# A change to a kernel

A Trainium2 kernel in raw Bass. Each change is traced through the code before it is run; then its result is given, and at the end why.

## The inputs

From the reference program:

~~~python
kernel_name = 'mk_lm_tower_d1_tok_ids2048_r4_6b1248'
_drawn_inputs = setup_inputs
def setup_inputs(seed: int=0):
    np.random.seed(seed)
    _w = jnp.asarray
    def _rec_inputs():
        import jax
        import jax.numpy as jnp
        _rk = jax.random.key(seed)
        x = jax.random.randint(jax.random.fold_in(_rk, 1), (4, 1024), 0, 168, jnp.int32)
        return x
    x = _rec_inputs()
    def _L0_tok_setup():
        import jax, jax.numpy as jnp
        import numpy as np
        NUM_SLOTS = 168
        NUM_CATS = 512
        BATCH, SEQ = (128, 200)
        key = jax.random.key(seed)
        k1, k2 = jax.random.split(key)
        inputs_hour = jax.random.randint(k1, (BATCH, SEQ), 0, NUM_SLOTS)
        catid_time_matrix = jax.random.normal(k2, (NUM_SLOTS, NUM_CATS), dtype=jnp.float32)
        return {'inputs_hour': inputs_hour, 'catid_time_matrix': catid_time_matrix}
    _L0_tok_all = _L0_tok_setup()
    _L0_tok_in = {k: v for k, v in _L0_tok_all.items() if k in ('catid_time_matrix',)}
    del _L0_tok_all
    def _L0_attn_setup():
        import jax, jax.numpy as jnp
        import numpy as np
        import math
        NUM_HEADS = 16
        key = jax.random.key(seed)
        ks = jax.random.split(key, 5)
        B, S, D = (2, 512, 512)
        scale = 1.0 / math.sqrt(D)
        return {'x': jax.random.normal(ks[0], (B, S, D), dtype=jnp.float32), 'Wq': jax.random.normal(ks[1], (D, D), dtype=jnp.float32) * scale, 'Wk': jax.random.normal(ks[2], (D, D), dtype=jnp.float32) * scale, 'Wv': jax.random.normal(ks[3], (D, D), dtype=jnp.float32) * scale, 'Wp': jax.random.normal(ks[4], (D, D), dtype=jnp.float32) * scale}
    _L0_attn_all = _L0_attn_setup()
    _L0_attn_in = {k: v for k, v in _L0_attn_all.items() if k in ('Wq', 'Wk', 'Wv', 'Wp')}
    del _L0_attn_all
    def _L0_ffn_setup():
        import jax, jax.numpy as jnp
        import numpy as np
        B, S, D_IN, D_OUT = (4, 512, 512, 512)
        EPS = 1e-10
        key = jax.random.key(seed)
        kx, kw, kb = jax.random.split(key, 3)
        x = jax.random.normal(kx, (B, S, D_IN), dtype=jnp.float32)
        weight = jax.random.normal(kw, (D_OUT, D_IN), dtype=jnp.float32) * 0.02
        bias = jax.random.normal(kb, (D_OUT,), dtype=jnp.float32) * 0.02
        return {'x': x, 'weight': weight, 'bias': bias}
    _L0_ffn_all = _L0_ffn_setup()
    _L0_ffn_in = {k: v for k, v in _L0_ffn_all.items() if k in ('weight', 'bias')}
    del _L0_ffn_all
    return {'x': x, 'L0_tok_catid_time_matrix': _L0_tok_in['catid_time_matrix'], 'L0_attn_Wq': _L0_attn_in['Wq'], 'L0_attn_Wk': _L0_attn_in['Wk'], 'L0_attn_Wv': _L0_attn_in['Wv'], 'L0_attn_Wp': _L0_attn_in['Wp'], 'L0_ffn_weight': _L0_ffn_in['weight'], 'L0_ffn_bias': _L0_ffn_in['bias']}
def setup_inputs(seed=0):
    import zlib
    import numpy as np
    out = dict(_drawn_inputs(seed))
    spreads = {}
    factors = {}
    for name, (base, spread) in spreads.items():
        noise = np.random.default_rng([zlib.crc32(name.encode()), seed]).standard_normal(out[name].shape)
        drawn = base * np.exp(spread * noise) if base else spread * noise
        out[name] = jnp.asarray(drawn.astype(out[name].dtype))
    for name, factor in factors.items():
        out[name] = (out[name] * factor).astype(out[name].dtype)
    return out
~~~

## The kernel

This version passes the check below. Parts that the changes do not touch are left out, as marked.

~~~python
from contextlib import ExitStack
import concourse.bass as bass
from concourse import mybir
ALU = mybir.AluOpType
ACT = mybir.ActivationFunctionType
AX = mybir.AxisListType
F32 = mybir.dt.float32
F16 = mybir.dt.float16
BF16 = mybir.dt.bfloat16
I32 = mybir.dt.int32
U32 = mybir.dt.uint32
ABSMAX = bass.bass_isa.ReduceOp.absmax
RADD = bass.bass_isa.ReduceOp.add
P = 128
LN_EPS = 1e-5
QUANT_EPS = 1e-10
NEG = -1e30
EXPONENT = 0x7F800000
X_SCALE = 1024.0
def lm_tower_kernel(nc, ids, table, wq_t, wk_t, wv_t, wp_t, wf_t, bias, out, probs_dram):
    B, S = ids.shape
    T, D = table.shape
    H = 16
    HD = D // H
    TB = T - P
    NT = B * S // P
    TPB = S // P
    PAIRS = NT // 2
    KC = D // P
    HG = 3
    NG = -(-H // HG)
    SLOTS = 2 * NG
    UH = 4
    GU = H // UH
    heads = [list(range(HG * g, min(HG * g + HG, H))) for g in range(NG)]
# ... lines 36 to 53 stand in the diff
    with ctx:
        def sb(name, shape, dt):
            return ctx.enter_context(nc.sbuf_tensor(name, shape, dt))
        def sem(name):
            return ctx.enter_context(nc.semaphore(name))
# ... lines 59 to 61 left out
        wq = sb("wq", [P, KC, D], F32)
        wk = sb("wk", [P, KC, D], F32)
        wv = sb("wv", [P, KC, D], F32)
        wp = sb("wp", [P, KC, D], F32)
        wf = sb("wf", [P, KC, D], F32)
        ids_row = sb("ids_row", [P, B * S], I32)
        ids_col = sb("ids_col", [P, NT], I32)
        bias_b = sb("bias_b", [P, D], F32)
        id_free = sb("id_free", [P, T], F32)
        id_part = sb("id_part", [P, 2], F32)
        ident = sb("ident", [P, P], F32)
        ident16 = sb("ident16", [P, P], BF16)
        tri = sb("tri", [P, P], F16)
        ones16 = sb("ones16", [P, P], F16)
# ... lines 76 to 86 left out
        amax = sb("amax", [P, 4, 2], F32)
        gmax = sb("gmax", [P, 4, 2], F32)
        kmax = sb("kmax", [P, 4], F32)
        kmag = sb("kmag", [P, 4], F32)
        power = sb("power", [P, 4], F32)
        upinv = sb("upinv", [P, 4], F32)
        up = sb("up", [P, 4], F32)
        down = sb("down", [P, 2], F32)
        downs = sb("downs", [P, 2], F32)
        qs = sb("qs", [P, 2, D], F32)
        qstack = sb("qstack", [P, 2, H, 2, HD], F16)
        ks = sb("ks", [P, KC, T], F32)
        khi = sb("khi", [P, KC, T], F16)
# ... lines 100 to 104 left out
        wp_s = wq
        packed = ids_row[:].bitcast(F16).rearrange("p (w c n) -> p w c n", w=4, c=KC)
        wp_hi, wp_lo, wneg, wtern = (packed[:, i] for i in range(4))
        wabs = sb("wabs", [P, 1], F32)
        wsum = sb("wsum", [P, 1], F32)
        thr = sb("thr", [P, 4], F32)
        oh_row = sb("oh_row", [P, 2, B * S], F16)
        oh_col = sb("oh_col", [P, B, TPB, T], F16)
# ... lines 113 to 122 stand in the diff
        WC = sb("WC", [P, NW, HG * T], F32)
        WT = sb("WT", [P, NWT, 4, P], F32)
        rden = sb("rden", [P, 2, H], F32)
        o32 = wk[:, 0:2, :]
        parts = oh_sum[:].rearrange("p b c t -> p (b c t)")[:, 0:8 * D].rearrange(
            "p (w s c i) -> p w s c i", w=4, s=2, c=KC)
        o_hi, o_lo, x_hi, x_lo = (parts[:, i] for i in range(4))
# ... lines 130 to 139 left out
        sc = [pb("sc0"), pb("sc1")]
        ring = [pb("ring0"), pb("ring1")]
        av = [pb("av0"), pb("av1")]
        tl = [pb("tl0"), pb("tl1")]
        s_tbl, s_ids_row, s_ids_col, s_bias = sem("tbl_in"), sem("ids_row_in"), sem("ids_col_in"), sem("bias_in")
        s_wq, s_wk, s_wv, s_wp, s_wf = (sem(f"w{n}_in") for n in "qkvpf")
# ... lines 146 to 152 stand in the diff
        s_wps, s_wphi, s_wplo = (sem(n) for n in ("wps_set", "wphi_set", "wplo_set"))
# ... lines 154 to 163 stand in the diff
        s_pid, s_prow, s_store = sem("prow_id_set"), [sem("prow_in0"), sem("prow_in1")], [sem("stored0"), sem("stored1")]
        probs_rows = probs_dram
        out_rows = out.rearrange("b (n p) d -> (b n p) d", p=P)
        ids_flat = ids.rearrange("b s -> (b s)")
        def known(p):
            return p.__class__ is int
        def group_behind(p, j, lag):
            back = (j - lag) // SLOTS
            q, jj = p + back, (j - lag) % SLOTS
            if known(p) and not 0 <= q < PAIRS:
                return None
            return q, jj
        def tile_behind(p, j, at):
            if (j - at) % NG:
                return None
            d = (j - at) // NG
            q, s = p + d // 2, d % 2
            if known(p) and not 0 <= q < PAIRS:
                return None
            return q, s
        def gkey(p, j, more=0):
            return p * SLOTS + (j + more)
        def nkey(p, s, more=0):
            return p * 2 + (s + more)
# ... lines 188 to 195 stand in the diff
        POOL_SLOTS = [jj for jj in range(SLOTS) if not by_dve(jj)]
        def wait_weighted(eng, q, jj):
            if by_dve(jj):
                eng.wait_ge(s_wdve, (q * len(DVE_SLOTS) + (DVE_SLOTS.index(jj) + 1)) * 2)
            else:
                eng.wait_ge(s_wpool, (q * len(POOL_SLOTS) + (POOL_SLOTS.index(jj) + 1)) * 2)
# ... lines 202 to 223 left out
        def weight(eng, ops, q, jj, c, done):
# ... lines 225 to 231 left out
            ops.tensor_tensor(wide, w[:, :, 0:P], c[:, :, 0:P].to_broadcast([P, n, P]), ALU.mult).then_inc(done, 1)
            ops.tensor_tensor(rest, w[:, :, P:T], c[:, :, P:T].to_broadcast([P, n, TB]), ALU.mult).then_inc(done, 1)
        block = ctx.enter_context(nc.Block())
        @block.sync
        def _(sp):
            sp.dma_start(tbl[:, 0, :], table[0:P, :]).then_inc(s_tbl, 16)
# ... lines 238 to 249 stand in the diff
                    sp.dma_start(kstack[HD * r:HD * r + HD, a::4, :], khi[HD * a:HD * a + HD, :, :]).then_inc(s_kst, 16)
            sp.wait_ge(s_klo, 1)
            for r in (2, 3):
                for a in range(4):
                    sp.dma_start(kstack[HD * r:HD * r + HD, a::4, :], klo[HD * a:HD * a + HD, :, :]).then_inc(s_kst, 16)
            sp.wait_ge(s_vb, 2)
            sp.wait_ge(s_zero, 2)
# ... lines 257 to 287 left out
        def _(pool):
# ... lines 289 to 313 left out
            def fetch(s):
                nc.gpsimd.indirect_dma_start(
                    prow[:, s, :], None, probs_rows[:, :],
                    bass.IndirectOffsetOnAxis(prow_id[:, s:s + 1].bitcast(U32), 0)).then_inc(s_prow[s], 16)
            for s in range(2):
                fetch_ids(0, s)
            pool.wait_ge(s_pdram, 32)
# ... lines 321 to 329 stand in the diff
            pool.wait_ge(s_bias, 16)
            def body(p):
                for j in range(SLOTS):
                    if (t := group_behind(p, j, LW)) is not None and not by_dve(j - LW):
                        q, jj = t
# ... lines 335 to 341 stand in the diff
                        nc.gpsimd.tensor_tensor(rstd[:, s:s + 1], vs[:, s:s + 1], neg_half[:, 0:1],
                                                ALU.pow).then_inc(s_rstd, 1)
                    if (t := tile_behind(p, j, B_AT)) is not None:
                        q, s = t
                        more = not known(q) or q < PAIRS - 1
                        pool.wait_ge(s_h2, nkey(q, s, 1))
# ... lines 348 to 355 left out
            for p in range(PEELED):
                body(p)
            with pool.Fori(PEELED, PAIRS - 1) as p:
                body(p)
            body(PAIRS - 1)
            body(PAIRS)
# ... lines 362 to 370 stand in the diff
                                     accum_out=esum[0:n, c:c + 1]).then_inc(s_exp0, 1)
            for half in range(2):
# ... lines 373 to 403 stand in the diff
                        q, jj = t
                        act.wait_ge(s_ring_in, ring_index(p, "t", j) + 1)
                        wait(act, s_av, gkey(q, jj, 1 - NWT))
                        used = (HG + 1 if len(heads[jj % NG]) == HG else 2) * P
                        nc.scalar.copy(WT[:, jj % NWT, 0:used // P, :], bank_at(p, "t", j)[:, 0:used].rearrange(
                            "p (a i) -> p a i", i=P)).then_inc(s_ring_out, 1)
                    if not known(p) or p < PAIRS - 1:
# ... lines 411 to 414 left out
                    if group_behind(p, j, 0) is not None:
                        n = len(heads[j % NG])
                        act.wait_ge(s_nb, gkey(p, j, 1))
                        if not known(p) or gkey(p, j) >= NW:
# ... lines 419 to 426 stand in the diff
                        wait(act, s_h, nkey(q, s, -1))
                        nc.scalar.copy(o_hi[:, s], tl[s][:].rearrange("p (c i) -> p c i", c=KC)).then_inc(s_ohi, 1)
                    if (t := tile_behind(p, j, XT_AT)) is not None:
                        q, s = t
                        act.wait_ge(s_xt, nkey(q, s, 1))
                        wait(act, s_y, nkey(q, s, -1))
                        nc.scalar.copy(x_hi[:, s], tl[s][:].rearrange("p (c i) -> p c i", c=KC)).then_inc(s_xhi, 1)
# ... lines 434 to 441 left out
        def _(dve):
            dve.wait_ge(s_tbl, 32)
            for c, n in ((0, P), (1, TB)):
                nc.vector.tensor_reduce(nmax[0:n, c:c + 1], tbl[0:n, c, :], AX.X, ALU.max,
                                        negate=True).then_inc(s_nmax, 1)
            for c, n in ((0, P), (1, TB)):
# ... lines 448 to 450 left out
                nc.vector.tensor_scalar(probs[0:n, c, :], probs[0:n, c, :], rsum[0:n, c:c + 1], None,
                                        ALU.mult).then_inc(s_probs, 1)
            for c, n in ((0, P), (1, TB)):
                dve.wait_ge(s_probs, c + 1)
                nc.vector.bn_stats(st0[0:n, c, :], probs[0:n, c, :]).then_inc(s_st0, 1)
                dve.wait_ge(s_st0, 2 * c + 1)
                nc.vector.bn_aggr(mv0[0:n, c, :], st0[0:n, c, :]).then_inc(s_st0, 1)
                dve.wait_ge(s_st0, 2 * c + 2)
# ... lines 459 to 472 stand in the diff
                nc.vector.tensor_tensor(oh_sum[:, :, c, :], oh_sum[:, :, c - 1, :], oh_col[:, :, c - 1, :],
                                        ALU.add).then_inc(s_ohsum, 1)
            dve.wait_ge(s_ids_row, 16)
            for c in range(2):
                nc.vector.tensor_scalar(oh_row[:, c, :], ids_row[:], id_part[:, c:c + 1], None,
                                        ALU.is_equal).then_inc(s_ohrow, 1)
            dve.wait_ge(s_zero, 1)
            for c in range(2):
                dve.wait_ge(s_k_ps, c + 1)
                nc.vector.tensor_reduce(amax[:, 1, c:c + 1], av[c][:, 0:2 * T], AX.X, ALU.max,
                                        apply_absolute_value=True).then_inc(s_amax, 1)
            for c, n in ((0, P), (1, TB)):
# ... lines 485 to 512 stand in the diff
            for c in range(2):
                nc.vector.tensor_scalar(ks[:, 2 * c:2 * c + 2, :].rearrange("p c t -> p (c t)"), av[c][:, 0:2 * T],
                                        up[:, 1:2], None, ALU.mult).then_inc(s_ks, 1)
            for kc, n in ((0, P), (1, TB)):
                dve.wait_ge(s_qs, kc + 1)
                dve.wait_ge(s_qhi, kc + 1)
                nc.vector.tensor_tensor(qstack[0:n, kc, :, 1, :], qs[0:n, kc, :].rearrange("p (h d) -> p h d", h=H),
                                        qstack[0:n, kc, :, 0, :], ALU.subtract).then_inc(s_qlo, 1)
# ... lines 521 to 526 stand in the diff
            nc.vector.tensor_scalar(v_a[:, :, 0:HD], ring[0][:].rearrange("p (h d) -> p h d", h=H), up[:, 2:3],
# ... lines 528 to 576 stand in the diff
                            wait_weighted(dve, q, jj)
                        nc.vector.tensor_copy(count_now[:, j // NG:j // NG + 1, :],
                                              count[:, bass.ds(p * 2 + j // NG, 1), :]).then_inc(s_now, 1)
                    if (t := group_behind(p, j, LW)) is not None and by_dve(j - LW):
                        q, jj = t
                        weight(dve, nc.vector, q, jj, count[:, bass.ds(q * 2 + jj // NG, 1), :], s_wdve)
                    for b, (h0, h1) in enumerate(((0, HB0), (HB0, H))):
                        if (t := tile_behind(p, j, O_AT[b])) is not None:
                            q, s = t
                            last = NG // 2 - 1 if b == 0 else NG - 1
                            dve.wait_ge(s_av, gkey(q, NG * s + last, 1))
                            a = av[b][:, 0:(h1 - h0) * V1].rearrange("p (h d) -> p h d", d=V1)
                            nc.vector.reciprocal(rden[:, s, h0:h1].unsqueeze(2), a[:, :, HD:V1]).then_inc(s_rden, 1)
                            dve.wait_ge(s_rden, nkey(q, s) * 2 + (b + 1))
                            wait(dve, s_ot, nkey(q, s, -1))
# ... lines 592 to 604 stand in the diff
                        dve.wait_ge(s_st, nkey(q, s, 1))
                        nc.vector.bn_aggr(mv[:, s, :], st[:, s, :]).then_inc(s_mv, 1)
                        dve.wait_ge(s_mv, nkey(q, s, 1))
                        wait(dve, s_rstd, nkey(q, s, -1))
                        nc.vector.tensor_scalar(vs[:, s:s + 1], mv[:, s, 1:2], LN_EPS, X_SCALE ** -2, ALU.add,
                                                ALU.mult).then_inc(s_vs, 1)
                    if (t := tile_behind(p, j, XN_AT)) is not None:
# ... lines 612 to 616 left out
                    if (t := tile_behind(p, j, XL_AT)) is not None:
# ... lines 618 to 620 left out
                        nc.vector.tensor_tensor(x_lo[:, s], tl[s][:].rearrange("p (c i) -> p c i", c=KC), x_hi[:, s],
                                                ALU.subtract).then_inc(s_xlo, 1)
                    if (t := tile_behind(p, j, OUT_AT)) is not None:
                        q, s = t
                        dve.wait_ge(s_y, nkey(q, s, 1))
                        dve.wait_ge(s_h2b, nkey(q, s, 1))
                        wait(dve, s_store[s], q * 16)
                        nc.vector.scalar_tensor_tensor(out=y[:, s, :], in0=tl[s][:], scalar=thr[:, 3:4],
# ... lines 629 to 634 stand in the diff
            body(PAIRS)
            body(PAIRS + 1)
        @block.tensor
        def _(pe):
            pe.wait_ge(s_const, 10)
            pe.wait_ge(s_lnt, 2)
            for half in range(2):
                for c in range(2):
                    cc = 2 * half + c
                    nc.tensor.transpose(tl[half][:, c * T:c * T + P], lnt[:, 0, cc * P:cc * P + P], ident[:])
# ... lines 645 to 650 stand in the diff
                for c in range(KC):
                    mm = nc.tensor.matmul(av[g // 2][:, (g % 2) * T:(g % 2) * T + T], wk[:, c, g * P:g * P + P],
                                          lnt_t[:, c, :], start=(c == 0), stop=(c == KC - 1), skip_group_check=True)
                if g % 2:
                    mm.then_inc(s_k_ps, 1)
            for w, loaded, banks, made in ((wq, s_wq, sc, s_q_ps), (wv, s_wv, ring, s_v_ps)):
                pe.wait_ge(loaded, 16)
                for kc, (t0, n) in enumerate(((0, P), (P, TB))):
# ... lines 659 to 678 stand in the diff
                        rhs = oh_row[:, kc, bass.ds(pair * (2 * P), 2 * P)]
                        mm = nc.tensor.matmul(bank[:, v * 2 * P:(v + 1) * 2 * P],
                                              qstack[:, kc, UH * u + 2 * v:UH * u + 2 * v + 2, :, :].rearrange(
                                                  "p h r d -> p (h r d)"), rhs, start=(kc == 0), stop=(kc == 1))
                mm.then_inc(s_ring_in, 1)
            pe.wait_ge(s_ohrow, 2)
            pe.wait_ge(s_qlo, 2)
            pe.wait_ge(s_qhi, 2)
            pe.wait_ge(s_zero, 3)
            pe.wait_ge(s_va, 2)
            for u in range(GU):
# ... lines 690 to 696 stand in the diff
                s, g = j // NG, j % NG
                n = len(heads[g])
# ... lines 699 to 709 stand in the diff
                n = len(heads[jj % NG])
                e = ring_index(p, "t", j)
                pe.wait_ge(s_ring_out, e - 1)
                wait_weighted(pe, q, jj)
                bank, w = bank_at(p, "t", j), WC[:, jj % NW, :]
                for a in range(n):
                    nc.tensor.transpose(bank[:, a * P:a * P + P], w[:, a * P:a * P + P], ident[:])
# ... lines 717 to 732 left out
            def turn(src, s):
                for c in range(KC):
                    mm = nc.tensor.transpose(tl[s][:, c * P:c * P + P], src[:, s, c * P:c * P + P], ident[:])
# ... lines 736 to 813 left out
~~~

## The check

Each version is built for the chip and then run in the instruction-level simulator with its race detector on. The run must end, and the outputs must be finite and agree with the reference within bounds. A version can fail by a data race, a semaphore race, a deadlock, NaN or inf, wrong values, a read of memory that it has not written, or a refusal by the build. The simulator fills memory that was never written with NaN and refuses most reads of bytes that still belong to an earlier tile.

## Change 1, to the kernel above

~~~diff
--- before.py
+++ after.py
@@ -36,18 +36,23 @@
     HB0 = HG * (NG // 2)
     V1 = HD + 1
     LW, LT, LA = 1, 3, 4
-    O_AT = (LA + NG // 2, LA + NG)
+    O_AT = (LA + NG - 1, LA + NG + 1)
     OT_AT = O_AT[1] + 1
     OL_AT = OT_AT + 1
-    H_AT = {OL_AT: range(0, 4), OL_AT + 1: range(4, 8), OL_AT + 2: range(8, 12)}
+    H_AT = {OL_AT + 1: range(0, 6), OL_AT + 2: range(6, 12)}
     N_AT = OL_AT + 3
-    XN_AT = N_AT + 1
+    ST_AT = N_AT + 1
+    XN_AT = ST_AT + 1
     XT_AT = XN_AT + 1
-    XL_AT = XT_AT + 2
-    Y_AT = {XL_AT + 1: range(0, 3), XL_AT + 2: range(3, 8)}
+    XL_AT = XT_AT + 1
+    Y_AT = {XL_AT + 1: range(0, 2), XL_AT + 2: range(2, 8)}
     B_AT = XL_AT + 1
     OUT_AT = XL_AT + 3
-    BY_DVE = (1,)
+    BY_DVE = (5,)
+    WP_AT, WF_AT = (0, 6), (0, 8)
+    MASK_AT = ((1, 0), (1, 2), (2, 0))
+    COUNTS_AHEAD = 12
+    G_AT = (7, 10, 11, 11)
     PEELED = 3
     INV_SQRT = float(HD) ** -0.5
     ctx = ExitStack()
@@ -113,10 +118,10 @@
         oh_sum = sb("oh_sum", [P, B, TPB, T], F16)
         count = sb("count", [P, NT, T], F32)
         mask = sb("mask", [P, NT, T], BF16)
+        mask_now = sb("mask_now", [P, 2, T], BF16)
         NW, NWT = 3, 3
         qx = sb("qx", [P, GU, 2, 2 * P], F16)
         q4 = sb("q4", [P, H, 2 * P], F16)
-        gm = sb("gm", [P, 4, HG], F32)
         nb = sb("nb", [P, 4, HG], F32)
         count_now = sb("count_now", [P, 2, T], F32)
         W = sb("W", [P, NW, HG, T], F32)
@@ -146,7 +151,7 @@
         s_const, s_zero, s_nmax, s_exp0, s_rsum = (sem(n) for n in ("const_set", "zero_set", "nmax_set", "exp0_done", "rsum_set"))
         s_probs, s_pdram, s_st0, s_var0, s_rstd0, s_lnt = (sem(n) for n in ("probs_set", "probs_stored", "st0_set", "var0_set", "rstd0_set", "lnt_set"))
         s_lntt_ps, s_lntt, s_q_ps, s_k_ps, s_v_ps = (sem(n) for n in ("lntT_psum", "lntT_set", "q_psum", "k_psum", "v_psum"))
-        s_amax, s_gmax, s_kmax, s_up, s_down = (sem(n) for n in ("amax_set", "gmax_set", "kmax_set", "up_set", "down_set"))
+        s_amax, s_gmax, s_kmax, s_up, s_downs, s_down = (sem(n) for n in ("amax_set", "gmax_set", "kmax_set", "up_set", "downs_set", "down_set"))
         s_qs, s_qhi, s_qlo = (sem(n) for n in ("qs_set", "qhi_set", "qlo_set"))
         s_ks, s_khi, s_klo, s_kst = (sem(n) for n in ("ks_set", "khi_set", "klo_set", "kstack_in"))
         s_va, s_vb, s_vrest = (sem(n) for n in ("va_set", "vb_set", "vrest_in"))
@@ -154,10 +159,10 @@
         s_wabs, s_wsum, s_thr, s_wneg, s_wtern = (sem(n) for n in ("wabs_set", "wsum_set", "thr_set", "wneg_set", "wtern_set"))
         s_ohrow, s_ohcol, s_ohsum, s_cnt_ps, s_cnt, s_mask = (sem(n) for n in ("ohrow_set", "ohcol_set", "ohsum_set", "count_psum", "count_set", "mask_set"))
         s_ring_in, s_ring_out = sem("ring_filled"), sem("ring_evacuated")
-        s_score, s_gm, s_nb, s_e = (sem(n) for n in ("scores_ready", "max_ready", "shift_ready", "exp_ready"))
+        s_score, s_nb, s_e = (sem(n) for n in ("scores_ready", "shift_ready", "exp_ready"))
         s_wpool, s_wdve = sem("weighted_by_pool"), sem("weighted_by_dve")
         s_q4 = [sem(f"q4_in{u}") for u in range(GU)]
-        s_av, s_now = sem("attended"), sem("count_now_set")
+        s_av, s_now, s_mnow = sem("attended"), sem("count_now_set"), sem("mask_now_set")
         s_rden, s_o, s_ot, s_ohi, s_olo = (sem(n) for n in ("rden_set", "o_ready", "oT_psum", "ohi_ready", "olo_ready"))
         s_h, s_h2, s_st, s_mv, s_vs, s_rstd, s_h2b = (sem(n) for n in ("h_psum", "h2_ready", "stats_ready", "meanvar_ready", "varscaled", "rstd_ready", "h2b_ready"))
         s_xn, s_xt, s_xhi, s_xlo, s_y, s_out = (sem(n) for n in ("xn_ready", "xT_psum", "xhi_ready", "xlo_ready", "y_psum", "out_ready"))
@@ -188,8 +193,9 @@
         def wait(eng, s, value):
             if not known(value) or value > 0:
                 eng.wait_ge(s, value)
+        assert all(G_AT[u] > NG + (UH * u + UH - 1) // HG - 1 for u in range(GU))
         def units_after(j):
-            return [u for u in range(GU) if (UH * u + UH - 1) // HG == j - NG]
+            return [u for u in range(GU) if G_AT[u] == j]
         def by_dve(jj):
             return jj % NG in BY_DVE
         DVE_SLOTS = [jj for jj in range(SLOTS) if by_dve(jj)]
@@ -238,12 +244,15 @@
             sp.dma_start(tbl[0:TB, 1, :], table[P:T, :]).then_inc(s_tbl, 16)
             sp.dma_start(ids_col[:], ids_flat.rearrange("(n p) -> p n", p=P), allow_slow_non_contiguous=True).then_inc(s_ids_col, 16)
             sp.dma_start(wk[:], wk_t.rearrange("(c p) n -> p c n", p=P)).then_inc(s_wk, 16)
+            sp.dma_start(ids_row[:], ids_flat.rearrange("(a n) -> a n", a=1).to_broadcast([P, B * S])).then_inc(s_ids_row, 16)
+            sp.dma_start(wq[:], wq_t.rearrange("(c p) n -> p c n", p=P)).then_inc(s_wq, 16)
             sp.dma_start(wv[:], wv_t.rearrange("(c p) n -> p c n", p=P)).then_inc(s_wv, 16)
-            sp.dma_start(wf[:], wf_t.rearrange("(c p) n -> p c n", p=P)).then_inc(s_wf, 16)
-            sp.dma_start(bias_b[:], bias.rearrange("(a d) -> a d", a=1).to_broadcast([P, D])).then_inc(s_bias, 16)
             sp.wait_ge(s_probs, 2)
             sp.dma_start(probs_rows[0:P, :], probs[:, 0, :]).then_inc(s_pdram, 16)
             sp.dma_start(probs_rows[P:T, :], probs[0:TB, 1, :]).then_inc(s_pdram, 16)
+            sp.dma_start(wp[:], wp_t.rearrange("(c p) n -> p c n", p=P)).then_inc(s_wp, 16)
+            sp.dma_start(wf[:], wf_t.rearrange("(c p) n -> p c n", p=P)).then_inc(s_wf, 16)
+            sp.dma_start(bias_b[:], bias.rearrange("(a d) -> a d", a=1).to_broadcast([P, D])).then_inc(s_bias, 16)
             sp.wait_ge(s_khi, 1)
             for r in (0, 1):
                 for a in range(4):
@@ -321,9 +330,10 @@
             pool.wait_ge(s_pid, 2)
             for s in range(2):
                 fetch(s)
-            pool.wait_ge(s_amax, 7)
-            nc.gpsimd.partition_all_reduce(gmax[:].rearrange("p a b -> p (a b)"),
-                                           amax[:].rearrange("p a b -> p (a b)"), P, ABSMAX).then_inc(s_gmax, 1)
+            for i, (w0, w1) in enumerate(((0, 2), (2, 4))):
+                pool.wait_ge(s_amax, (4, 7)[i])
+                nc.gpsimd.partition_all_reduce(gmax[:, w0:w1, :].rearrange("p a b -> p (a b)"),
+                                               amax[:, w0:w1, :].rearrange("p a b -> p (a b)"), P, ABSMAX).then_inc(s_gmax, 1)
             pool.wait_ge(s_wabs, 1)
             nc.gpsimd.partition_all_reduce(wsum[:], wabs[:], P, RADD).then_inc(s_wsum, 1)
             pool.wait_ge(s_cnt, NT)
@@ -335,7 +345,7 @@
                         if jj % NG == 0:
                             pool.wait_ge(s_now, nkey(q, jj // NG, 1))
                         weight(pool, nc.gpsimd, q, jj, count_now[:, jj // NG:jj // NG + 1, :], s_wpool)
-                    if (t := tile_behind(p, j, N_AT)) is not None:
+                    if (t := tile_behind(p, j, ST_AT)) is not None:
                         q, s = t
                         pool.wait_ge(s_vs, nkey(q, s, 1))
                         wait(pool, s_xn, nkey(q, s, -1))
@@ -362,9 +372,6 @@
             body(PAIRS + 1)
         @block.scalar
         def _(act):
-            act.dma_start(ids_row[:], ids_flat.rearrange("(a n) -> a n", a=1).to_broadcast([P, B * S])).then_inc(s_ids_row, 16)
-            act.dma_start(wq[:], wq_t.rearrange("(c p) n -> p c n", p=P)).then_inc(s_wq, 16)
-            act.dma_start(wp[:], wp_t.rearrange("(c p) n -> p c n", p=P)).then_inc(s_wp, 16)
             for c, n in ((0, P), (1, TB)):
                 act.wait_ge(s_nmax, c + 1)
                 nc.scalar.activation(probs[0:n, c, :], tbl[0:n, c, :], ACT.Exp, bias=nmax[0:n, c:c + 1],
@@ -373,31 +380,30 @@
                 act.wait_ge(s_lntt_ps, half + 1)
                 nc.scalar.copy(lnt_t[:, 2 * half:2 * half + 2, :],
                                tl[half][:, 0:2 * T].rearrange("p (c t) -> p c t", t=T)).then_inc(s_lntt, 1)
-            for c in range(TPB):
-                for b2 in range(2):
-                    e = 2 * c + b2
-                    act.wait_ge(s_cnt_ps, e + 1)
-                    for b in range(2):
-                        nc.scalar.copy(count[:, (2 * b2 + b) * TPB + c, :],
-                                       tl[e % 2][:, b * T:b * T + T]).then_inc(s_cnt, 1)
-                if c == 0:
-                    act.wait_ge(s_zero, 3)
-                    for kc, n in ((0, P), (1, TB)):
-                        act.wait_ge(s_qs, kc + 1)
-                        src = qs[0:n, kc, :].rearrange("p (h d) -> p h d", h=H)
-                        nc.scalar.copy(qstack[0:n, kc, :, 0, :], src).then_inc(s_qhi, 1)
-                    act.wait_ge(s_ks, 2)
-                    nc.scalar.copy(khi[:], ks[:]).then_inc(s_khi, 1)
+            def evacuate_counts(e):
+                act.wait_ge(s_cnt_ps, e + 1)
+                for b in range(2):
+                    nc.scalar.copy(count[:, (2 * (e % 2) + b) * TPB + e // 2, :],
+                                   tl[e % 2][:, b * T:b * T + T]).then_inc(s_cnt, 1)
+            for e in range(COUNTS_AHEAD):
+                evacuate_counts(e)
+            act.wait_ge(s_zero, 3)
+            for kc, n in ((0, P), (1, TB)):
+                act.wait_ge(s_qs, kc + 1)
+                src = qs[0:n, kc, :].rearrange("p (h d) -> p h d", h=H)
+                nc.scalar.copy(qstack[0:n, kc, :, 0, :], src).then_inc(s_qhi, 1)
+            act.wait_ge(s_ks, 2)
+            nc.scalar.copy(khi[:], ks[:]).then_inc(s_khi, 1)
+            for e in range(COUNTS_AHEAD, 2 * TPB):
+                evacuate_counts(e)
             def evacuate_gather(u, bank):
                 nc.scalar.copy(qx[:, u, :, :], bank[:].rearrange("p (v i) -> p v i", v=2)).then_inc(s_ring_out, 1)
             for u in range(GU):
                 act.wait_ge(s_ring_in, u + 1)
                 evacuate_gather(u, ring[u % 2])
-            act.wait_ge(s_wps, 1)
-            nc.scalar.copy(wp_hi, wp_s[:]).then_inc(s_wphi, 1)
-            act.wait_ge(s_down, 1)
-            unscale = act.alloc_register("unscale")
-            act.reg_load(unscale, down[0:1, 0:1].bitcast(I32))
+            act.wait_ge(s_wf, 16)
+            nc.scalar.activation(ids_row[:, 0:KC * D].bitcast(F32), wf[:].rearrange("p c n -> p (c n)"), ACT.Abs,
+                                 accum_out=wabs[:]).then_inc(s_wabs, 1)
             def body(p):
                 for j in range(SLOTS):
                     if (t := group_behind(p, j, LT)) is not None:
@@ -419,8 +425,11 @@
                             wait_weighted(act, p + (j - NW) // SLOTS, (j - NW) % SLOTS)
                         for a in range(n):
                             ex = nc.scalar.activation(W[:, j % NW, a, :], sc[j % 2][:, a * T:a * T + T], ACT.Exp,
-                                                      bias=nb[:, j % 4, a:a + 1], scale=unscale)
+                                                      bias=nb[:, j % 4, a:a + 1], scale=-1.0)
                         ex.then_inc(s_e, 1)
+                    if known(p) and (p, j) == WP_AT:
+                        act.wait_ge(s_wps, 1)
+                        nc.scalar.copy(wp_hi, wp_s[:]).then_inc(s_wphi, 1)
                     if (t := tile_behind(p, j, OT_AT)) is not None:
                         q, s = t
                         act.wait_ge(s_ot, nkey(q, s, 1))
@@ -459,14 +468,18 @@
                 nc.vector.tensor_scalar(var0[0:n, c:c + 1], mv0[0:n, c, 1:2], LN_EPS, None, ALU.add).then_inc(s_var0, 1)
             dve.wait_ge(s_ids_col, 16)
             dve.wait_ge(s_const, 10)
-            nc.vector.tensor_tensor(
-                oh_col[:].rearrange("p b c t -> p (b c) t"), ids_col[:].unsqueeze(2).to_broadcast([P, NT, T]),
-                id_free[:].unsqueeze(1).to_broadcast([P, NT, T]), ALU.is_equal).then_inc(s_ohcol, 1)
+            def one_hot(b):
+                nc.vector.tensor_tensor(
+                    oh_col[:, b], ids_col[:, b * TPB:(b + 1) * TPB].unsqueeze(2).to_broadcast([P, TPB, T]),
+                    id_free[:].unsqueeze(1).to_broadcast([P, TPB, T]), ALU.is_equal).then_inc(s_ohcol, 1)
+            one_hot(0)
             for c, n in ((0, P), (1, TB)):
                 dve.wait_ge(s_rstd0, c + 1)
                 nc.vector.tensor_scalar(lnt[0:n, c, :], probs[0:n, c, :], mv0[0:n, c, 0:1], rstd0[0:n, c:c + 1],
                                         ALU.subtract, ALU.mult).then_inc(s_lnt, 1)
-            dve.wait_ge(s_ohcol, 1)
+            for b in range(1, B):
+                one_hot(b)
+            dve.wait_ge(s_ohcol, B)
             nc.vector.tensor_copy(oh_sum[:, :, 1, :], oh_col[:, :, 0, :]).then_inc(s_ohsum, 1)
             for c in range(2, TPB):
                 dve.wait_ge(s_ohsum, c - 1)
@@ -485,28 +498,22 @@
                 dve.wait_ge(s_q_ps, c + 1)
                 nc.vector.tensor_reduce(amax[0:n, 0, c:c + 1], sc[c][0:n, :], AX.X, ALU.max,
                                         apply_absolute_value=True).then_inc(s_amax, 1)
-            for c, n in ((0, P), (1, TB)):
-                dve.wait_ge(s_v_ps, c + 1)
-                nc.vector.tensor_reduce(amax[0:n, 2, c:c + 1], ring[c][0:n, :], AX.X, ALU.max,
-                                        apply_absolute_value=True).then_inc(s_amax, 1)
-            dve.wait_ge(s_wp, 16)
-            nc.vector.tensor_reduce(amax[:, 3, 0:1], wp[:].rearrange("p c n -> p (c n)"), AX.X, ALU.max,
-                                    apply_absolute_value=True).then_inc(s_amax, 1)
-            dve.wait_ge(s_gmax, 1)
-            nc.vector.tensor_reduce(kmax[:], gmax[:], AX.X, ALU.max).then_inc(s_kmax, 1)
-            dve.wait_ge(s_kmax, 1)
-            nc.vector.tensor_scalar(kmag[:], kmax[:], 1e-18, None, ALU.max).then_inc(s_kmax, 1)
-            dve.wait_ge(s_kmax, 2)
-            nc.vector.tensor_scalar(power[:].bitcast(U32), kmag[:].bitcast(U32), EXPONENT, None,
-                                    ALU.bitwise_and).then_inc(s_kmax, 1)
-            nc.vector.tensor_scalar(upinv[:].bitcast(U32), kmag[:].bitcast(U32), EXPONENT, EXPONENT,
-                                    ALU.bitwise_and, ALU.bitwise_xor).then_inc(s_kmax, 1)
-            dve.wait_ge(s_kmax, 4)
-            nc.vector.tensor_scalar(up[:], upinv[:], 4096.0, None, ALU.mult).then_inc(s_up, 1)
-            nc.vector.tensor_tensor(downs[:], power[:, 0:4:2], power[:, 1:4:2], ALU.mult).then_inc(s_kmax, 1)
-            dve.wait_ge(s_kmax, 5)
-            nc.vector.tensor_scalar(down[:, 0:1], downs[:, 0:1], 2.0 ** -26, INV_SQRT, ALU.mult, ALU.mult)
-            nc.vector.tensor_scalar(down[:, 1:2], downs[:, 1:2], 2.0 ** -26, None, ALU.mult).then_inc(s_down, 1)
+            def scale_up(i, w0, w1):
+                dve.wait_ge(s_gmax, i + 1)
+                nc.vector.tensor_reduce(kmax[:, w0:w1], gmax[:, w0:w1, :], AX.X, ALU.max).then_inc(s_kmax, 1)
+                dve.wait_ge(s_kmax, 4 * i + 1)
+                nc.vector.tensor_scalar(kmag[:, w0:w1], kmax[:, w0:w1], 1e-18, None, ALU.max).then_inc(s_kmax, 1)
+                dve.wait_ge(s_kmax, 4 * i + 2)
+                nc.vector.tensor_scalar(power[:, w0:w1].bitcast(U32), kmag[:, w0:w1].bitcast(U32), EXPONENT, None,
+                                        ALU.bitwise_and).then_inc(s_kmax, 1)
+                nc.vector.tensor_scalar(upinv[:, w0:w1].bitcast(U32), kmag[:, w0:w1].bitcast(U32), EXPONENT, EXPONENT,
+                                        ALU.bitwise_and, ALU.bitwise_xor).then_inc(s_kmax, 1)
+                dve.wait_ge(s_kmax, 4 * i + 4)
+                nc.vector.tensor_scalar(up[:, w0:w1], upinv[:, w0:w1], 4096.0, None, ALU.mult).then_inc(s_up, 1)
+            scale_up(0, 0, 2)
+            nc.vector.tensor_tensor(downs[:, 0:1], power[:, 0:1], power[:, 1:2], ALU.mult).then_inc(s_downs, 1)
+            dve.wait_ge(s_downs, 1)
+            nc.vector.tensor_scalar(down[:, 0:1], downs[:, 0:1], -2.0 ** -26, INV_SQRT, ALU.mult, ALU.mult).then_inc(s_down, 1)
             dve.wait_ge(s_up, 1)
             for kc, n in ((0, P), (1, TB)):
                 nc.vector.tensor_scalar(qs[0:n, kc, :], sc[kc][0:n, :], up[0:n, 0:1], None, ALU.mult).then_inc(s_qs, 1)
@@ -521,6 +528,15 @@
             dve.wait_ge(s_khi, 1)
             dve.wait_ge(s_ks, 2)
             nc.vector.tensor_tensor(klo[:], ks[:], khi[:], ALU.subtract).then_inc(s_klo, 1)
+            dve.wait_ge(s_wp, 16)
+            nc.vector.tensor_reduce(amax[:, 3, 0:1], wp[:].rearrange("p c n -> p (c n)"), AX.X, ALU.max,
+                                    apply_absolute_value=True).then_inc(s_amax, 1)
+            for c, n in ((0, P), (1, TB)):
+                dve.wait_ge(s_v_ps, c + 1)
+                nc.vector.tensor_reduce(amax[0:n, 2, c:c + 1], ring[c][0:n, :], AX.X, ALU.max,
+                                        apply_absolute_value=True).then_inc(s_amax, 1)
+            scale_up(1, 2, 4)
+            dve.wait_ge(s_up, 2)
             nc.vector.tensor_scalar(v_b[:, :, 0:HD], ring[1][0:TB, :].rearrange("p (h d) -> p h d", h=H), up[0:TB, 2:3],
                                     None, ALU.mult).then_inc(s_vb, 1)
             nc.vector.memset(v_b[:, :, HD:V1], 1.0).then_inc(s_vb, 1)
@@ -528,49 +544,67 @@
                                     None, ALU.mult).then_inc(s_va, 1)
             nc.vector.memset(v_a[:, :, HD:V1], 1.0).then_inc(s_va, 1)
             dve.wait_ge(s_cnt, NT)
-            for half in range(2):
-                h = slice(half * NT // 2, (half + 1) * NT // 2)
+            def make_mask(b):
+                h = slice(b * TPB, (b + 1) * TPB)
                 nc.vector.tensor_scalar(mask[:, h, :], count[:, h, :], 0.0, NEG, ALU.is_equal, ALU.mult).then_inc(s_mask, 1)
-            dve.wait_ge(s_q_ps, 2)
-            nc.vector.tensor_scalar(wp_s[:], wp[:], up[:, 3:4], None, ALU.mult).then_inc(s_wps, 1)
-            dve.wait_ge(s_wf, 16)
-            nc.vector.tensor_reduce(wabs[:], wf[:].rearrange("p c n -> p (c n)"), AX.X, ALU.add,
-                                    apply_absolute_value=True).then_inc(s_wabs, 1)
-            dve.wait_ge(s_wphi, 1)
-            dve.wait_ge(s_wps, 1)
-            nc.vector.tensor_tensor(wp_lo, wp_s[:], wp_hi, ALU.subtract).then_inc(s_wplo, 1)
-            dve.wait_ge(s_wsum, 1)
-            nc.vector.tensor_scalar(thr[:, 0:1], wsum[:], 1.0 / (D * D), None, ALU.mult).then_inc(s_thr, 1)
-            dve.wait_ge(s_thr, 1)
-            nc.vector.tensor_scalar(thr[:, 1:2], thr[:, 0:1], QUANT_EPS, 0.5, ALU.add, ALU.mult).then_inc(s_thr, 1)
-            nc.vector.tensor_scalar(thr[:, 3:4], thr[:, 0:1], 1.0 / X_SCALE, None, ALU.mult).then_inc(s_thr, 1)
-            dve.wait_ge(s_thr, 3)
-            nc.vector.tensor_scalar(thr[:, 2:3], thr[:, 1:2], -1.0, None, ALU.mult).then_inc(s_thr, 1)
-            dve.wait_ge(s_thr, 4)
-            nc.vector.tensor_scalar(wneg, wf[:], thr[:, 2:3], None, ALU.is_lt).then_inc(s_wneg, 1)
-            dve.wait_ge(s_wneg, 1)
-            nc.vector.scalar_tensor_tensor(out=wtern.rearrange("p c n -> p (c n)"),
-                                           in0=wf[:].rearrange("p c n -> p (c n)"), scalar=thr[:, 1:2],
-                                           in1=wneg.rearrange("p c n -> p (c n)"), op0=ALU.is_gt,
-                                           op1=ALU.subtract).then_inc(s_wtern, 1)
+            make_mask(0)
+            def prepare_wp():
+                nc.vector.tensor_tensor(downs[:, 1:2], power[:, 2:3], power[:, 3:4], ALU.mult).then_inc(s_downs, 1)
+                dve.wait_ge(s_downs, 2)
+                nc.vector.tensor_scalar(down[:, 1:2], downs[:, 1:2], 2.0 ** -26, None, ALU.mult).then_inc(s_down, 1)
+                nc.vector.tensor_scalar(wp_s[:], wp[:], up[:, 3:4], None, ALU.mult).then_inc(s_wps, 1)
+                dve.wait_ge(s_wphi, 1)
+                dve.wait_ge(s_wps, 1)
+                nc.vector.tensor_tensor(wp_lo, wp_s[:], wp_hi, ALU.subtract).then_inc(s_wplo, 1)
+            def prepare_wf():
+                dve.wait_ge(s_wsum, 1)
+                nc.vector.tensor_scalar(thr[:, 0:1], wsum[:], 1.0 / (D * D), None, ALU.mult).then_inc(s_thr, 1)
+                dve.wait_ge(s_thr, 1)
+                nc.vector.tensor_scalar(thr[:, 1:2], thr[:, 0:1], QUANT_EPS, 0.5, ALU.add, ALU.mult).then_inc(s_thr, 1)
+                nc.vector.tensor_scalar(thr[:, 3:4], thr[:, 0:1], 1.0 / X_SCALE, None, ALU.mult).then_inc(s_thr, 1)
+                dve.wait_ge(s_thr, 3)
+                nc.vector.tensor_scalar(thr[:, 2:3], thr[:, 1:2], -1.0, None, ALU.mult).then_inc(s_thr, 1)
+                dve.wait_ge(s_thr, 4)
+                nc.vector.tensor_scalar(wneg, wf[:], thr[:, 2:3], None, ALU.is_lt).then_inc(s_wneg, 1)
+                dve.wait_ge(s_wneg, 1)
+                nc.vector.scalar_tensor_tensor(out=wtern.rearrange("p c n -> p (c n)"),
+                                               in0=wf[:].rearrange("p c n -> p (c n)"), scalar=thr[:, 1:2],
+                                               in1=wneg.rearrange("p c n -> p (c n)"), op0=ALU.is_gt,
+                                               op1=ALU.subtract).then_inc(s_wtern, 1)
             dve.wait_ge(s_down, 1)
+            scores_out = dve.alloc_register("scores_out")
+            def copy_mask(q, s):
+                nc.vector.tensor_copy(mask_now[:, s % 2:s % 2 + 1, :],
+                                      mask[:, bass.ds(q * 2 + s, 1), :]).then_inc(s_mnow, 1)
+            dve.wait_ge(s_mask, 1)
+            copy_mask(0, 0)
+            dve.wait_ge(s_mnow, 1)
             def body(p):
                 for j in range(SLOTS):
-                    if (t := tile_behind(p, j, OL_AT)) is not None:
-                        q, s = t
-                        dve.wait_ge(s_ohi, nkey(q, s, 1))
-                        wait(dve, s_h, nkey(q, s, -1))
-                        nc.vector.tensor_tensor(o_lo[:, s], tl[s][:].rearrange("p (c i) -> p c i", c=KC), o_hi[:, s],
-                                                ALU.subtract).then_inc(s_olo, 1)
                     if group_behind(p, j, 0) is not None:
                         n = len(heads[j % NG])
-                        dve.wait_ge(s_score, gkey(p, j, 1))
-                        nc.vector.tensor_reduce(gm[:, j % 4, 0:n], sc[j % 2][:, 0:n * T].rearrange("p (a t) -> p a t", a=n),
-                                                AX.X, ALU.max, negate=True).then_inc(s_gm, 1)
-                        dve.wait_ge(s_gm, gkey(p, j, 1))
-                        wait(dve, s_e, gkey(p, j, -3))
-                        nc.vector.tensor_scalar(nb[:, j % 4, 0:n], gm[:, j % 4, 0:n], down[:, 0:1], None,
-                                                ALU.mult).then_inc(s_nb, 1)
+                        if j % NG == 0:
+                            wait(dve, s_mnow, nkey(p, j // NG, 1))
+                        if known(p):
+                            dve.wait_ge(s_score, gkey(p, j, 1))
+                        else:
+                            dve.reg_add(scores_out, scores_out, 1)
+                            dve.wait_ge(s_down, 1)
+                            dve.wait_ge(s_score, scores_out)
+                        m = mask_now[:, j // NG, :]
+                        for a in range(n):
+                            scored = sc[j % 2][:, a * T:a * T + T]
+                            mx = nc.vector.tensor_tensor_reduce(scored, scored, m, down[:, 0:1], -NEG, ALU.add, ALU.min,
+                                                                nb[:, j % 4, a:a + 1])
+                        mx.then_inc(s_nb, 1)
+                    if known(p) and (p, j) == WP_AT:
+                        prepare_wp()
+                    if known(p) and (p, j) == WF_AT:
+                        prepare_wf()
+                    if known(p) and (p, j) in MASK_AT:
+                        make_mask(MASK_AT.index((p, j)) + 1)
+                    if j % NG == NG - 2 and group_behind(p, j, -2) is not None:
+                        copy_mask(p, j // NG + 1)
                     if j % NG == 0 and group_behind(p, j, 0) is not None:
                         if not known(p) or p > 0:
                             q, jj = p - 1, j + NG - 1
@@ -592,13 +626,23 @@
                             nc.vector.tensor_tensor(
                                 o32[:, s, HD * h0:HD * h1].rearrange("p (h d) -> p h d", d=HD), a[:, :, 0:HD],
                                 rden[:, s, h0:h1].unsqueeze(2).to_broadcast([P, h1 - h0, HD]), ALU.mult).then_inc(s_o, 1)
+                    if (t := tile_behind(p, j, OL_AT)) is not None:
+                        q, s = t
+                        dve.wait_ge(s_ohi, nkey(q, s, 1))
+                        wait(dve, s_h, nkey(q, s, -1))
+                        nc.vector.tensor_tensor(o_lo[:, s], tl[s][:].rearrange("p (c i) -> p c i", c=KC), o_hi[:, s],
+                                                ALU.subtract).then_inc(s_olo, 1)
                     if (t := tile_behind(p, j, N_AT)) is not None:
                         q, s = t
                         dve.wait_ge(s_h, nkey(q, s, 1))
                         dve.wait_ge(s_prow[s], q * 16 + 16)
+                        if known(q) and q == 0:
+                            dve.wait_ge(s_down, 2)
                         wait(dve, s_h2b, nkey(q, s, -1))
                         nc.vector.scalar_tensor_tensor(out=h2[:, s, :], in0=tl[s][:], scalar=down[:, 1:2],
                                                        in1=prow[:, s, :], op0=ALU.mult, op1=ALU.add).then_inc(s_h2, 1)
+                    if (t := tile_behind(p, j, ST_AT)) is not None:
+                        q, s = t
                         dve.wait_ge(s_h2, nkey(q, s, 1))
                         nc.vector.bn_stats(st[:, s, :], h2[:, s, :]).then_inc(s_st, 1)
                         dve.wait_ge(s_down, 1)
@@ -629,6 +673,7 @@
                                                        in1=h2b[:, s, :], op0=ALU.mult, op1=ALU.add).then_inc(s_out, 1)
             for p in range(PEELED):
                 body(p)
+            dve.reg_mov(scores_out, PEELED * SLOTS)
             with dve.Fori(PEELED, PAIRS - 1) as p:
                 body(p)
             body(PAIRS - 1)
@@ -645,6 +690,24 @@
                     mm = nc.tensor.transpose(tl[half][:, c * T + P:c * T + T], lnt[0:TB, 1, cc * P:cc * P + P],
                                              ident[0:TB, 0:TB])
                 mm.then_inc(s_lntt_ps, 1)
+            done_counts = iter(range(2 * TPB))
+            def counts(n):
+                for _ in range(n):
+                    e = next(done_counts)
+                    c, b2 = e // 2, e % 2
+                    if e == 0:
+                        pe.wait_ge(s_ohcol, B)
+                    if c:
+                        pe.wait_ge(s_ohsum, c)
+                    if e == 0:
+                        pe.wait_ge(s_lntt, 2)
+                    wait(pe, s_cnt, 2 * (e - 1))
+                    bank = tl[e % 2][:, 0:2 * T].rearrange("p (b t) -> p b t", b=2)
+                    mm = nc.tensor.matmul(bank, tri[:], oh_col[:, 2 * b2:2 * b2 + 2, c, :], start=True, stop=(c == 0))
+                    if c:
+                        mm = nc.tensor.matmul(bank, ones16[:], oh_sum[:, 2 * b2:2 * b2 + 2, c, :],
+                                              start=False, stop=True)
+                    mm.then_inc(s_cnt_ps, 1)
             pe.wait_ge(s_lntt, 2)
             pe.wait_ge(s_wk, 16)
             for g in range(KC):
@@ -659,20 +722,9 @@
                     for c in range(KC):
                         mm = nc.tensor.matmul(banks[kc][0:n, :], lnt_t[:, c, t0:t0 + n], w[:, c, :],
                                               start=(c == 0), stop=(c == KC - 1))
-                    mm.then_inc(made, 1)
-            pe.wait_ge(s_ohcol, 1)
-            for c in range(TPB):
-                if c:
-                    pe.wait_ge(s_ohsum, c)
-                for b2 in range(2):
-                    e = 2 * c + b2
-                    wait(pe, s_cnt, 2 * (e - 1))
-                    bank = tl[e % 2][:, 0:2 * T].rearrange("p (b t) -> p b t", b=2)
-                    mm = nc.tensor.matmul(bank, tri[:], oh_col[:, 2 * b2:2 * b2 + 2, c, :], start=True, stop=(c == 0))
-                    if c:
-                        mm = nc.tensor.matmul(bank, ones16[:], oh_sum[:, 2 * b2:2 * b2 + 2, c, :],
-                                              start=False, stop=True)
-                    mm.then_inc(s_cnt_ps, 1)
+                        if c == KC - 1:
+                            mm.then_inc(made, 1)
+                        counts(1)
             def gather(pair, u, bank):
                 for v in range(UH // 2):
                     for kc in range(2):
@@ -690,7 +742,6 @@
                 wait(pe, s_ring_out, u - 1)
                 gather(0, u, ring[u % 2])
             pe.wait_ge(s_ks, 2)
-            pe.wait_ge(s_mask, 2)
             pe.wait_ge(s_kst, 16 * 16)
             pe.wait_ge(s_vrest, 16 * HG)
             def scores(p, j):
@@ -699,11 +750,9 @@
                 for u in sorted({heads[g][0] // UH, heads[g][-1] // UH}):
                     pe.wait_ge(s_q4[u], p * 64 + 64)
                 wait(pe, s_e, gkey(p, j, -1))
-                m = mask[:, bass.ds(p * 2 + s, 1), :].to_broadcast([P, n, T])
-                nc.tensor.matmul(sc[j % 2][:, 0:n * T], ident16[:], m, start=True, stop=False, skip_group_check=True)
                 for a, h in enumerate(heads[g]):
                     mm = nc.tensor.matmul(sc[j % 2][:, a * T:a * T + T], q4[:, h, s * P:s * P + P], kstack[:, h, :],
-                                          start=False, stop=(a == n - 1), skip_group_check=True)
+                                          start=True, stop=True, skip_group_check=True)
                 mm.then_inc(s_score, 1)
             def transposes(p, j):
                 q, jj = group_behind(p, j, LT)
~~~

### Trace

1. Hunks in order.
- Constants: O_AT (7,10)→(9,11), a later tile pipeline with ST_AT, BY_DVE (1,)→(5,), and new WP_AT, WF_AT, MASK_AT, COUNTS_AHEAD, G_AT.
- Buffers and semaphores: `mask_now` in, `gm` out; s_downs and s_mnow in, s_gm out.
- `units_after` reads G_AT.
- SP: all input loads now sit on this queue.
- Pool: the absmax reduce is split in two; rstd moves to ST_AT.
- ACT: loads removed, counts split at 12, `wabs` made by Abs into ids_row bytes, `scale=-1.0`, wp_hi moved to slot (0,6).
- DVE: one_hot per batch, scale_up twice, masks per batch, `tensor_tensor_reduce` in place in sc, wp and wf work inside the body, the register `scores_out`.
- PE: counts interleaved with the q and v matmuls; the mask matmul removed; every score matmul has start=True.

2. Sizes: NT=32, TPB=8, PAIRS=16, KC=4, T=168, NG=6, SLOTS=12. SBUF grows 672 B and loses 48 B, so the space sum is skipped.

3. Does the prologue deadlock? `counts(1)` runs once per c: 2 weights × 2 kc × 4 = 16 = 2*TPB. Count e needs s_cnt ≥ 2(e-1). ACT evacuates e=0..11 and then waits on s_qs. PE can therefore issue up to e=13, and stops at e=14 (needs 26, has 24). s_q_ps reaches 2 before e=7 is issued. DVE then has s_amax=4 (two k, two q), Pool's first reduce waits for exactly 4, and `scale_up(0, 0, 2)` and the qs and ks writes follow without any v. ACT does qhi and khi, then e=12. PE finishes v, and DVE's later `dve.wait_ge(s_v_ps, c + 1)` passes. No cycle.

4. Counts: e=0 waits s_ohcol 4 and s_lntt 2, so tl[0] and tl[1] are free. For c≥1, s_ohsum ≥ c matches the slice written by the c-th increment. ACT's index (2*(e%2)+b)*8+e//2 equals the old one. Increments total 32 = NT.

5. scale_up arithmetic: each call adds 4 to s_kmax, so the waits are 1, 2, 4 and then 5, 6, 8. `downs[:, 0:1]` reads power after s_kmax 4. down[:,0] waits s_downs 1; down[:,1] waits 2. v_b and v_a read up[:,2] after s_up 2. Pool's second reduce waits 7 (wp is the fifth, v the sixth and seventh). The two reduces touch disjoint columns.

6. Is ids_row still in use when ACT's Abs writes elements 0..2047? Its readers are the oh_row instructions. ACT has waited s_ring_in up to 4, and PE waited `s_ohrow, 2` before those gathers. The junk lies over wp_hi and wp_lo. wp_hi is written later by ACT, after the exp of group 6, which waits for Pool's weighting of group 3, and Pool waits `s_wabs` 1 before any weighting; wp_lo is written by DVE after s_wphi 1, which follows the Abs on ACT's FIFO queue. wneg and wtern occupy elements 2048..4095.

7. The removed `s_q_ps` wait before wp_s, which is wq: DVE already waited s_q_ps 2 in the q absmax loop, so PE has finished reading wq.

8. Slot (0,6): DVE waits s_wphi there; ACT supplies it after the exp of group 6. That exp needs nb 6, which DVE makes above prepare_wp, and the weighting of group 3, which Pool does at its j=4 using count_now[0]. ACT's WT copy at j=6 is group 3 too. Nothing needs DVE's later j=6 work. (0,8): s_wsum needs only Abs and Pool's reduce, both ahead of the loops.

9. Scores: each head's matmul is alone in its columns with start=True. The Trainium skill's PSUM page says first_mm clears bits over the bank and leaves the data, so earlier heads' 168 columns survive and nothing accumulates on them later. The width is 504 of 512.

10. The reduce: one input is PSUM fp32, the other SBUF bf16, the output is fp32 PSUM; the page allows one PSUM input. With add, a scale of negative down[:,0] and min from 1e30, sc becomes -(s+mask)·|down| and nb its row minimum. ACT's exp(-sc+nb) is then exp(x-max). Masked entries are large positive in sc and yield 0; they stay finite since |down| is small, and the diagonal is unmasked. That the builder takes a [P,1] operand for the scale is not stated by the Trainium skill; pointer scalars as such are legal on this engine.

11. Was the dropped `wait(dve, s_e, gkey(p, j, -3))` needed for nb[j%4]? DVE waits s_score ≥ 12p+j+1, and PE waited s_e ≥ 12p+j-1 before those scores, so exp j-4 is complete. The same chain frees sc[j%2] before PE rewrites it.

12. `scores_out`: reg_mov sets 36; at p=3, j=0 it becomes 37 = gkey(3,0,1). It gains 12 per trip; at p=14, j=11 it is 180 = 15·12. body(15) uses constants.

13. mask_now: the prologue copy makes s_mnow 1; j=4 copies tile 2p+1 and j=10 copies 2p+2. At (1,0) the wait is 3: 1+2. In body(15), j=10 gives q=16 and is skipped. Batch 1's mask (tiles 8..15) is made at (1,0) and first copied at p=3, j=10. No wait on s_mask 2 exists, but later s_mnow waits follow later copies on the same FIFO engine, so make_mask has completed. Batches 2 and 3 are made by (2,0), needed from p=7.

14. BY_DVE=5 raises the sharpest question. DVE overwrites count_now[0] at (p,0) after `wait_weighted(dve, q, jj)` with jj=5. That used to be Pool's last read; now it waits on DVE's own s_wdve. Can Pool still be reading count_now[0] for group 4 of p-1? DVE has already passed s_score ≥ 12p+1 this trip. PE had s_e ≥ 12p-1, so exp of group 10 of p-1 is done, and before it ACT waited for Pool's weighting of group 7. Two increments per group on s_wpool put group 4 behind that. For j=6, exp (p,4) implies weighting of (p,1), after all of p-1. The order holds through this chain.

15. Late pipeline: OT=12, OL=13, H=14 and 15, N=16, ST=17, XN=18, XT=19, XL=20, Y=21 and 22, OUT=23. The same tl[s] is next turned at 24, past OUT. The last tile ends at slot 186+23=209, inside body 17 (204..215). H still covers 0..11 and Y 0..7. av[0] is read at 9, before its next write at 10; av[1] at 11, before 13. s_rden order stays b0, b1 per tile. h2's down[:,1] waits s_down 2 at q=0, in peeled p=1. rstd at ST follows vs, before XN.

16. G_AT puts units 2 and 3 both at j=11. The printed assert gives 7>6, 10>7, 11>8, 11>10, and scores of the next pair need u0 first. ring_index, bank_at and the loops over the units are left out; `units_after` returns a list, and ring fills per pair remain 12+4.

17. Weighing: no printed line gives a fault. The riskiest new access is the count_now overwrite of step 14, closed by `dve.wait_ge(s_score, scores_out)` together with PE's `wait(pe, s_e, gkey(p, j, -1))`. What remains is the unseen ring bookkeeping and the reduce's operand form. The forecast is a pass.

Verdict before the run: it passes the check (chance of passing: 79 in 100).

### Result

The version passed the check.

## Why change 1 passed

A near version deadlocked:

~~~text
DeadlockException: Deadlock detected!
simulate(): machine quiescent with 26 timeline(s) still parked — deadlock:
  core 0 I-109: parked on SemWait { wait: SyncWait { sync_type: semaphore, id: 156, ant_name: Some("ring_evacuated"), wait_mode: sem_ge_imm, wait_value: Some(10), wait_reg: None }, receive_overhead_ns: 0 }
  core 0 I-1601: parked on SemWait { wait: SyncWait { sync_type: semaphore, id: 157, ant_name: Some("scores_ready"), wait_mode: sem_ge_imm, wait_value: Some(5), wait_reg: None }, receive_overhead_ns: 7 }
[cut]
~~~

From that version to this one:

~~~diff
--- before.py
+++ after.py
@@ -331,11 +331,10 @@
             for s in range(2):
                 fetch(s)
-            for i, (w0, w1) in enumerate(((0, 2), (2, 3), (3, 4))):
-                if i == 2:
-                    pool.wait_ge(s_wabs, 1)
-                    nc.gpsimd.partition_all_reduce(wsum[:], wabs[:], P, RADD).then_inc(s_wsum, 1)
-                pool.wait_ge(s_amax, (4, 6, 7)[i])
+            for i, (w0, w1) in enumerate(((0, 2), (2, 4))):
+                pool.wait_ge(s_amax, (4, 7)[i])
                 nc.gpsimd.partition_all_reduce(gmax[:, w0:w1, :].rearrange("p a b -> p (a b)"),
                                                amax[:, w0:w1, :].rearrange("p a b -> p (a b)"), P, ABSMAX).then_inc(s_gmax, 1)
+            pool.wait_ge(s_wabs, 1)
+            nc.gpsimd.partition_all_reduce(wsum[:], wabs[:], P, RADD).then_inc(s_wsum, 1)
             pool.wait_ge(s_cnt, NT)
             pool.wait_ge(s_bias, 16)
@@ -530,9 +529,12 @@
             dve.wait_ge(s_ks, 2)
             nc.vector.tensor_tensor(klo[:], ks[:], khi[:], ALU.subtract).then_inc(s_klo, 1)
+            dve.wait_ge(s_wp, 16)
+            nc.vector.tensor_reduce(amax[:, 3, 0:1], wp[:].rearrange("p c n -> p (c n)"), AX.X, ALU.max,
+                                    apply_absolute_value=True).then_inc(s_amax, 1)
             for c, n in ((0, P), (1, TB)):
                 dve.wait_ge(s_v_ps, c + 1)
                 nc.vector.tensor_reduce(amax[0:n, 2, c:c + 1], ring[c][0:n, :], AX.X, ALU.max,
                                         apply_absolute_value=True).then_inc(s_amax, 1)
-            scale_up(1, 2, 3)
+            scale_up(1, 2, 4)
             dve.wait_ge(s_up, 2)
             nc.vector.tensor_scalar(v_b[:, :, 0:HD], ring[1][0:TB, :].rearrange("p (h d) -> p h d", h=H), up[0:TB, 2:3],
@@ -548,12 +550,7 @@
             make_mask(0)
             def prepare_wp():
-                dve.wait_ge(s_wp, 16)
-                nc.vector.tensor_reduce(amax[:, 3, 0:1], wp[:].rearrange("p c n -> p (c n)"), AX.X, ALU.max,
-                                        apply_absolute_value=True).then_inc(s_amax, 1)
-                scale_up(2, 3, 4)
                 nc.vector.tensor_tensor(downs[:, 1:2], power[:, 2:3], power[:, 3:4], ALU.mult).then_inc(s_downs, 1)
                 dve.wait_ge(s_downs, 2)
                 nc.vector.tensor_scalar(down[:, 1:2], downs[:, 1:2], 2.0 ** -26, None, ALU.mult).then_inc(s_down, 1)
-                dve.wait_ge(s_up, 3)
                 nc.vector.tensor_scalar(wp_s[:], wp[:], up[:, 3:4], None, ALU.mult).then_inc(s_wps, 1)
                 dve.wait_ge(s_wphi, 1)
~~~

The tightest place is Pool's prologue. Pool weights no group until `pool.wait_ge(s_amax, (4, 7)[i])` and `pool.wait_ge(s_wabs, 1)` have passed, so both must be supplied without Pool's body. Here DVE makes the wp maximum before its body (fifth increment) and the two v maxima follow (sixth, seventh).

In the near version the wp maximum stood in `prepare_wp()`, which runs at `WP_AT` (0, 6) inside DVE's body, while Pool still waited for `s_amax` 7 before its own body. DVE gets there only after the scores of groups 0 to 6. PE's transposes of group 0 at j=3 need Pool's weighting, as does ACT's exp of group 3. The message shows a wait for `scores_ready` 5, which equals `gkey(0, 4, 1)`: likely DVE at (0, 4), short of (0, 6). The owner of the `ring_evacuated` 10 wait is not named, and Pool's wait is not among the lines shown.

That the `s_wabs` wait stands behind the second reduce, as it already did in the near version, matters too. ACT's Abs follows the gathers, PE's gathers wait `s_va` 2, and v_a needs `s_up` 2 from that reduce. The opposite order with two reduces would close a cycle; not run.

The rule comes from the code: an engine's queue is served in order, so a prologue wait must not depend on its own later body.

On a chip. No chip run of this version is shown, and a pass in the simulator leaves that open.

The trace in hindsight. The forecast was right. Steps 5 and 8 carry the deciding facts: the second reduce waits 7, with wp fifth and v sixth and seventh, and Abs and Pool's reduce stand ahead of the loops. Neither step says that Pool's weighting sits behind that wait, nor why `s_wabs` must follow the second reduce. The passing run settles for the simulator the doubt of step 10, the [P,1] scale operand, and of step 16, the ring bookkeeping. Step 16 rested on left-out lines.

To carry over. When setup work moves into a software-pipelined body, check every wait in another engine's prologue: if its increment now comes from a trip that needs that engine's body, the kernel deadlocks.
